# A change to a kernel

A Trainium2 kernel in raw Bass. Each change is traced through the code before it is run; then its result is given, and at the end why.

## The inputs

From the reference program:

~~~python
kernel_name = 'mk_early_fusion_d1_tok_img1024_r4_a6e3a4'
~~~

The reference program's inputs, by name, type and shape:

~~~text
x: float32 [32, 3, 96, 96]
txt: float32 [32, 77, 256]
L0_tok_W: float32 [256, 768]
L0_tok_b: float32 [256]
L0_tok_cls_token: float32 [1, 1, 256]
L0_tok_pos_enc: float32 [1, 37, 256]
L0_attn_Wq: float32 [256, 1024]
L0_attn_Wk: float32 [256, 1024]
L0_attn_Wv: float32 [256, 1024]
L0_attn_Wo: float32 [1024, 256]
L0_ffn_router_w: float32 [256, 8]
L0_ffn_router_b: float32 [8]
L0_ffn_w1: float32 [8, 256, 1024]
L0_ffn_b1: float32 [8, 1024]
L0_ffn_w2: float32 [8, 1024, 256]
L0_ffn_b2: float32 [8, 256]
~~~

## The kernel

This version passes the check below. Parts that the changes do not touch are left out, as marked.

~~~python
from contextlib import ExitStack
import concourse.bass as bass
from concourse import mybir
F32 = mybir.dt.float32
F32R = mybir.dt.float32r
BF16 = mybir.dt.bfloat16
I32 = mybir.dt.int32
ALU = mybir.AluOpType
ACT = mybir.ActivationFunctionType
AX = mybir.AxisListType
B, CH, IMG = 32, 3, 96
PX = 16
# ... lines 13 to 15 left out
T = 1 + NP + TXT
D = 256
# ... lines 18 to 26 left out
GB = 4
G = B // GB
GT = GB * T
KC = D // 128
# ... lines 31 to 33 left out
HPX = PX // 2
ROW = 272
GATE0, ID = D, D + E
# ... lines 37 to 40 left out
XJOBS = [(k, part) for k in range(KC) for part in SLOT_PARTS]
# ... lines 42 to 44 left out
CONSTS, SMALL = 9, 64
PIX = 16 * 2 * CH * GB
TOKENS = 16 * (2 + GB)
assert CAP == CT * T and GT <= 512 and IMG == NPS * PX
def build(nc, x, txt, tokW, tok_b, cls_token, pos_enc, Wq, Wk, Wv, Wo,
          router_w, router_b, w1, b1, w2, b2, out, slots):
    ctx = ExitStack()
    with ctx:
# ... lines 53 to 77 left out
        wo_hi = place("wo_hi", [128, HP, D], F32R)
        wo_lo = place("wo_lo", [128, HP, D], F32R)
        embW = place("embW", [2 * PR, HPX, D])
        pix = place("pix", [2 * PR, GB, NPS, IMG])
        emb = place("emb", [2 * NP, 2, D])
        base = place("base", [T, D])
        hraw = place("hraw", [T, GB, D])
        xn = place("xn", [T, GB, D])
        hx = place("hx", [T, GB, D])
        h2 = place("h2", [T, GB, D])
        xT_hi = place("xT_hi", [128, KC, GT], F32R)
        xT_lo = place("xT_lo", [128, KC, GT], F32R)
        qT = place("qT", [128, 2, GT])
# ... lines 91 to 96 left out
        oT_hi = place("oT_hi", [128, HP, GT], F32R)
        oT_lo = place("oT_lo", [128, HP, GT], F32R)
        oT_end = used[0]
        x2T = place("x2T", [128, KC, GT])
        rows = place("rows", [T, GB, ROW])
# ... lines 102 to 105 left out
        st1 = place("st1", [T, GB, 6])
        mv1 = place("mv1", [T, GB, 2])
        ve1 = place("ve1", [T, GB])
        rstd1 = place("rstd1", [T, GB])
        st2 = place("st2", [T, GB, 6])
        mv2 = place("mv2", [T, GB, 2])
        ve2 = place("ve2", [T, GB])
        rstd2 = place("rstd2", [T, GB])
# ... lines 114 to 126 left out
        before = place("before", [T, GB + 1, E], BF16)
# ... lines 128 to 139 left out
        brow = place("brow", [T, D])
# ... lines 141 to 144 left out
        w2_hi = place("w2_hi", [128, MC, D], F32R)
        w2_lo = place("w2_lo", [128, MC, D], F32R)
        b2b = place("b2b", [T, E, D])
# ... lines 148 to 155 left out
        ysum = place("ysum", [T, CT, D])
        yout = place("yout", [T, CT, D])
# ... lines 158 to 160 left out
        bank = [psum(f"bank{i}") for i in range(3)]
# ... lines 162 to 164 left out
        ident_zero, ident_done = sem("ident_zero"), sem("ident_done")
        mask_zero, masks_done = sem("mask_zero"), sem("masks_done")
        upto_one, consts_done = sem("upto_one"), sem("consts_done")
        fill_done, base_zero, key_pad = sem("fill_done"), sem("base_zero"), sem("key_pad")
        tokW_in, b1_in, small_in = sem("tokW_in"), sem("b1_in"), sem("small_in")
        stage_a_in, stage_b_in = sem("stage_a_in"), sem("stage_b_in")
        stage_a_hi, stage_b_hi = sem("stage_a_hi"), sem("stage_b_hi")
        stage_a_lo, stage_b_lo = sem("stage_a_lo"), sem("stage_b_lo")
        pix_in, tokens_in = sem("pix_in"), sem("tokens_in")
        slots_cleared, out_set = sem("slots_cleared"), sem("out_set")
        filled = sem("filled")
        act_drained, dve_drained = sem("act_drained"), sem("dve_drained")
        x_hi = sem("x_hi")
        scores_done, max_done, bias_done = sem("scores_done"), sem("max_done"), sem("bias_done")
        exp_done, recip_done, normed = sem("exp_done"), sem("recip_done"), sem("normed")
        pT_done, pT_copied = sem("pT_done"), sem("pT_copied")
        o_done, o_hi, o_lo = sem("o_done"), sem("o_hi"), sem("o_lo")
        based, hx_done = sem("based"), sem("hx_done")
        stats1, moments1, vareps1, rstd1_done, xn_done = (sem(n) for n in ("stats1", "moments1", "vareps1", "rstd1_done", "xn_done"))
        stats2, moments2, vareps2, rstd2_done, xn2_done = (sem(n) for n in ("stats2", "moments2", "vareps2", "rstd2_done", "xn2_done"))
        routed, lexp_done = sem("routed"), sem("lexp_done")
        dispatched = sem("dispatched")
        waits_passed = sem("waits_passed")
        b2_in, slots_in, meta_done = sem("b2_in"), sem("slots_in"), sem("meta_done")
        w1_hi_done, w1_lo_done, w2_hi_done, w2_lo_done = (sem(n) for n in ("w1_hi_done", "w1_lo_done", "w2_hi_done", "w2_lo_done"))
        w1_in, w2_in = sem("w1_in"), sem("w2_in")
        e_filled, gelu_done, hid_hi_done, hid_done = (sem(n) for n in ("e_filled", "gelu_done", "hid_hi_done", "hid_done"))
        xs_hi, xs_done, y_done, gated, added = (sem(n) for n in ("xs_hi", "xs_done", "y_done", "gated", "added"))
# ... lines 193 to 199 stand in the diff
        def body_jobs(first, last):
            jobs = []
            for n in range(PAIRS):
                if n < LAST_QK:
                    jobs.append(next_qk(n) + (("ad", "d")[n % 2],))
                if not last and n == AT_E:
                    jobs.append(("E", 0, "d"))
                if not first and n == AT_Y:
                    jobs += [("Y", 0, "a"), ("Y", 1, "d")]
                if not first and n == AT_L:
                    jobs.append(("L", 0, "d"))
                if not first and n == AT_C:
                    jobs.append(("C", 0, "d"))
            if not last:
                jobs += [("X", 0, "ad"), ("X", 1, "ad")]
                for b in range(GB):
                    jobs += [("V", 2 * b, "a"), ("V", 2 * b + 1, "d")]
            jobs += [("O", 0, "d"), ("O", 1, "d")]
            if not last:
                jobs += [("Q", 0, "d"), ("K", 0, "ad"), ("Q", 1, "d")]
            return jobs
        START_JOBS = []
        seen = {}
        for name, by in START:
            START_JOBS.append((name, seen.get(name, 0), by))
            seen[name] = seen.get(name, 0) + 1
        END_JOBS = [("Y", 0, "a"), ("Y", 1, "d"), ("L", 0, "d"), ("C", 0, "d")]
        FIRST, STEADY, LAST = body_jobs(True, False), body_jobs(False, False), body_jobs(False, True)
        def count(jobs, engine=None):
# ... lines 229 to 236 left out
        def sequence(g):
            if isinstance(g, int) and g == 0:
                return START_JOBS + FIRST, len(START_JOBS)
            own = LAST if isinstance(g, int) and g == G - 1 else STEADY
            prev = START_JOBS + FIRST + STEADY
            return prev + own, len(prev)
        class Jobs:
            def __init__(self, where):
                if isinstance(where, str) and where == "start":
                    self.seq, self.at, self.g = START_JOBS, 0, None
                elif isinstance(where, str):
                    self.seq = START_JOBS + FIRST + STEADY * (G - 2) + LAST + END_JOBS
                    self.at, self.g = len(self.seq) - len(END_JOBS), None
                else:
                    self.seq, self.at = sequence(where)
                    self.g = where
            def index(self, name, k):
                for i in range(self.at, len(self.seq)):
                    if self.seq[i][:2] == (name, k):
                        return i
                raise KeyError((name, k))
            def bank(self, name, k):
                return bank[self.index(name, k) % len(bank)]
            def total(self, i, engine=None):
                own = count(self.seq[self.at:i + 1], engine) if i >= self.at else -count(self.seq[i + 1:self.at], engine)
                if self.g is None:
                    return count(self.seq[:i + 1], engine)
                return before_body(self.g, engine) + own
            def last_before(self, name, k):
                return max(i for i in range(self.at) if self.seq[i][:2] == (name, k))
            def filled(self, name, k):
                return self.total(self.index(name, k))
            def emptied(self, i):
                sems = {"a": act_drained, "d": dve_drained}
                return [(sems[e], self.total(i, e)) for e in self.seq[i][2]]
            def drained(self, name, k):
                return self.emptied(self.index(name, k))
            def bank_free(self, name, k):
                i = self.index(name, k) - len(bank)
                return self.emptied(i) if i >= 0 else []
        NF, NX = 2 * MC, len(XJOBS)
        EJ = NF + NX + CT
        ebanks = bank + o_bank
        def ebank(j):
            return ebanks[j % EB]
        def e_count(e, j, last=False):
# ... lines 283 to 297 left out
        def attention_over(eng):
            eng.wait_ge(dispatched, 16 * TOPK * B)
            eng.wait_ge(out_set, 16 * G)
        @block.sync
        def _(sp):
            def load_pixels(g):
                for q in range(2):
                    for c in range(CH):
                        w = IMG - q * HPX
                        p0 = 2 * PX * c + q
                        for b in range(GB):
                            src = x[bass.ds(GB * g + b, 1), c, :, q * HPX:IMG].rearrange("b (n r) w -> r (b n) w", r=PX)
                            sp.dma_start(pix[p0:p0 + 2 * PX - 1:2, b, :, 0:w], src).then_inc(pix_in, 16)
            def load_text(g):
                sp.dma_start(hraw[1 + NP:T, :, :], txt[bass.ts(g, GB)].rearrange("b t d -> t b d")).then_inc(tokens_in, 16)
                sp.dma_start(hraw[0:1, :, :], cls_token.broadcast_to([1, GB, D])).then_inc(tokens_in, 16)
            def place_patches():
                for b in range(GB):
                    p0 = (b % 2) * NP
                    sp.dma_start(hraw[1:1 + NP, b, :], emb[p0:p0 + NP, b // 2, :]).then_inc(tokens_in, 16)
            def set_out(g):
                sp.dma_start(out[bass.ts(g, GT), :].rearrange("(b t) d -> t b d", t=T), h2[:, :, :]).then_inc(out_set, 16)
            sp.dma_start(tok_raw[:, :, :], tokW.rearrange("(c p) f -> p c f", p=128)).then_inc(tokW_in, 16)
            load_pixels(0)
            load_text(0)
            sp.dma_start(b1_raw[:, :], b1.rearrange("e (m p) -> (e m) p", p=128)).then_inc(b1_in, 16)
            sp.dma_start(stage_b[:, :].rearrange("p (c n) -> p c n", c=KC), Wq.rearrange("(c p) n -> p c n", p=128)).then_inc(stage_b_in, 16)
            sp.wait_ge(fill_done, 2)
            for e in range(E):
                sp.dma_start(slots[e * CAP:(e + 1) * CAP, :].rearrange("(t p) r -> p t r", p=T), fill[:, :, :]).then_inc(slots_cleared, 16)
            sp.dma_start(out[B * T:B * T + CAP, :].rearrange("(t p) r -> p t r", p=T), fill[:, :, 0:D]).then_inc(slots_cleared, 16)
            jobs = Jobs("start")
            wait_all(sp, jobs.drained("E", 0))
            place_patches()
            sp.wait_ge(filled, jobs.filled("E", 0))
            load_pixels(1)
            sp.wait_ge(stage_b_lo, 1)
            sp.dma_start(stage_b[:, :].rearrange("p (c n) -> p c n", c=HP), Wo.rearrange("(c p) n -> p c n", p=128)).then_inc(stage_b_in, 16)
# ... lines 336 to 342 stand in the diff
                    set_out(g - 1)
                if not last:
                    wait_all(sp, jobs.drained("E", 0))
                    place_patches()
                if not last and not (isinstance(g, int) and g == G - 2):
                    sp.wait_ge(filled, jobs.filled("E", 0))
                    load_pixels(g + 2)
            body(0, first=True)
            with sp.Fori(1, G - 2) as g:
                body(g)
            body(G - 2)
            body(G - 1, last=True)
            jobs = Jobs(G - 1)
            wait_all(sp, jobs.drained("O", 1))
            set_out(G - 1)
            sp.wait_ge(stage_a_lo, 2)
            sp.wait_ge(stage_b_lo, 2)
            def load_w1(e):
                sp.dma_start(stage_a[:, :].rearrange("p (c n) -> p c n", c=KC), w1[bass.ds(e, 1)].rearrange("e (c p) n -> p (e c) n", p=128)).then_inc(w1_in, 16)
            def load_w2(e):
                sp.dma_start(stage_b[:, :].rearrange("p (c n) -> p c n", c=MC), w2[bass.ds(e, 1)].rearrange("e (c p) n -> p (e c) n", p=128)).then_inc(w2_in, 16)
            def load_slots(e):
                sp.dma_start(xs[:, :, :], slots[bass.ts(e, CAP), :].rearrange("(t p) r -> p t r", p=T)).then_inc(slots_in, 16)
            load_w1(0)
            load_w2(0)
            attention_over(sp)
            sp.dma_start(b2b[:, :, :], b2.rearrange("(o e) d -> o e d", o=1).broadcast_to([T, E, D])).then_inc(b2_in, 16)
            load_slots(0)
            sp.wait_ge(w1_lo_done, 4)
            load_w1(1)
            def expert(e, last=False):
                sp.wait_ge(meta_done, 2 * e + 2)
                if not last:
                    load_slots(e + 1)
                sp.wait_ge(w2_lo_done, 4 * e + 4)
                if not last:
                    load_w2(e + 1)
                if not last and not (isinstance(e, int) and e == E - 2):
                    sp.wait_ge(w1_lo_done, 4 * e + 8)
                    load_w1(e + 2)
            with sp.Fori(0, E - 2) as e:
# ... lines 384 to 386 left out
            sp.wait_ge(added, 16 * CT * E)
        @block.gpsimd
        def _(pool):
            def after(*waits):
                wait_apart(pool, *waits)
            pool.memset(ident[:, :], 0.0).then_inc(ident_zero, 1)
            pool.wait_ge(ident_zero, 1)
            pool.affine_select(out=ident[:, :], in_=ident[:, :], compare_op=ALU.not_equal, fill=1.0, base=0,
                               pattern=[[-1, 128]], channel_multiplier=1).then_inc(ident_done, 1)
            pool.memset(fill[:, :, :], 0.0).then_inc(fill_done, 1)
            pool.memset(base[:, :], 0.0).then_inc(base_zero, 1)
            pool.memset(brow[:, :], 0.0).then_inc(base_zero, 1)
            pool.wait_ge(fill_done, 1)
            pool.iota(fill[:, :, ID:ID + 1], pattern=[[T, CT], [1, 1]], base=B * T, channel_multiplier=1,
                      allow_small_or_imprecise_dtypes=True).then_inc(fill_done, 1)
            pool.memset(mask[:, :], 0.0).then_inc(mask_zero, 1)
            pool.memset(upto[:, :], 1.0).then_inc(mask_zero, 1)
            pool.memset(ones[:, :], 1.0).then_inc(consts_done, 1)
            pool.memset(neg_half[:, :], -0.5).then_inc(consts_done, 1)
            pool.memset(rows[:, :, :], 0.0).then_inc(consts_done, 1)
            pool.memset(before[:, 0, :], 0.0).then_inc(consts_done, 1)
            pool.wait_ge(mask_zero, 2)
            pool.affine_select(out=mask[:, :], in_=mask[:, :], compare_op=ALU.is_ge, fill=NEG, base=0,
                               pattern=[[-1, T]], channel_multiplier=1).then_inc(consts_done, 1)
            pool.affine_select(out=upto[:, :], in_=upto[:, :], compare_op=ALU.is_ge, fill=0.0, base=0,
                               pattern=[[1, T]], channel_multiplier=-1).then_inc(consts_done, 1)
            pool.iota(io8[:, :, :], pattern=[[0, GB], [1, E]], base=-E, channel_multiplier=0,
                      allow_small_or_imprecise_dtypes=True).then_inc(consts_done, 1)
            pool.iota(tokid[:, :], pattern=[[T, GB]], base=0, channel_multiplier=1,
# ... lines 416 to 424 stand in the diff
                after((vareps, k + 1))
                pool.tensor_tensor(out_t[:, :], ve[:, :], neg_half[:, :], ALU.pow).then_inc(done, 1)
            def dispatch(k, i):
                after((routed, ROUTE_STEPS * (k + 1)), (slots_cleared, 16 * (E + 1)))
# ... lines 429 to 456 stand in the diff
                            dispatch(g - 1, i)
            body(0, first=True)
            with pool.Fori(1, G - 1) as g:
                body(g)
            body(G - 1, last=True)
            rstd(G - 1, moments2, vareps2, rstd2_done, mv2, ve2, rstd2)
            for i in range(TOPK * GB):
                dispatch(G - 1, i)
            def split_w2(e):
                after((w2_in, 16 * e + 16))
                if not (isinstance(e, int) and e == 0):
                    after((e_filled, e_count(e, -1)))
                for k in range(4):
                    c = slice(2 * k, 2 * k + 2)
                    stage = stage_b[:, :].rearrange("p (c n) -> p c n", c=MC)
                    pool.tensor_copy(w2_hi[:, c, :], stage[:, c, :]).then_inc(w2_hi_done, 1)
                    after((w2_hi_done, 4 * e + k + 1))
                    pool.tensor_tensor(w2_lo[:, c, :], stage[:, c, :], w2_hi[:, c, :].bitcast(F32), ALU.subtract).then_inc(w2_lo_done, 1)
            def add_results(e):
                for t in range(CT):
                    after((y_done, CT * e + t + 1))
                    if t == 0:
                        if isinstance(e, int) and e == 0:
                            after((slots_cleared, 16 * (E + 1)))
                        else:
                            after((added, 16 * CT * e))
                    pool.tensor_scalar(yout[:, t, :], ysum[:, t, :], gate[:, t:t + 1], 1.0, ALU.mult, ALU.mult).then_inc(gated, 1)
                    after((gated, CT * e + t + 1))
                    pool.indirect_dma_start(out, bass.IndirectOffsetOnAxis(ap=dest[:, t:t + 1], axis=0),
                                            yout[:, t, :], None, compute_op=ALU.add).then_inc(added, 16)
# ... lines 487 to 493 left out
        def _(act):
            act.dma_start(stage_a[:, :].rearrange("p (c n) -> p c n", c=KC), Wv.rearrange("(c p) n -> p c n", p=128)).then_inc(stage_a_in, 16)
            act.dma_start(router_sb[:, :, :], router_w.rearrange("(c p) e -> p c e", p=128)).then_inc(small_in, 16)
            act.dma_start(router_bb[:, :, :], router_b.rearrange("(o b e) -> o b e", o=1, b=1).broadcast_to([T, GB, E])).then_inc(small_in, 16)
            act.wait_ge(base_zero, 2)
            act.dma_start(base[0:1 + NP, :], pos_enc[0, :, :]).then_inc(small_in, 16)
            act.dma_start(brow[1:1 + NP, :], tok_b.rearrange("(o d) -> o d", o=1).broadcast_to([NP, D])).then_inc(small_in, 16)
            def drain(jobs, name, k, dst, src, **kw):
                act.wait_ge(filled, jobs.filled(name, k))
                act.activation(dst, src, ACT.Copy, **kw).then_inc(act_drained, 1)
            def drain_x(jobs, k):
                drain(jobs, "X", k, xT_hi[:, k, :], jobs.bank("X", k)[:, 0:GT])
            def drain_k(jobs, c):
                drain(jobs, "K", c, kT[0:DK, c % 2, :, 0, :], jobs.bank("K", c)[0:DK, 0:GT].rearrange("p (b t) -> p b t", b=GB))
            def drain_v(jobs, b):
                drain(jobs, "V", 2 * b, vv[:, b, 0:512], jobs.bank("V", 2 * b)[0:T, :])
            def drain_y(jobs):
                drain(jobs, "Y", 0, x2T[:, 0, :], jobs.bank("Y", 0)[:, 0:GT])
            jobs = Jobs("start")
            for k in range(4):
                drain(jobs, "W", k, embW[:, 2 * k:2 * k + 2, :], jobs.bank("W", k)[0:2 * PR, :].rearrange("p (j d) -> p j d", j=2))
# ... lines 515 to 533 left out
            def body(g, first=False, last=False):
                jobs = Jobs(g)
                for n in range(PAIRS + 3):
# ... lines 537 to 547 left out
                    if not first and n == AT_Y + 1:
# ... lines 549 to 557 left out
                    if not first and n == AT_L + 2:
# ... lines 559 to 568 left out
            with act.Fori(1, G - 1) as g:
                body(g)
            body(G - 1, last=True)
            drain_y(Jobs("end"))
            router_exp(G - 1)
            def split_w1(k):
                c = slice(k % 2 * 512, k % 2 * 512 + 512)
# ... lines 576 to 600 left out
                first_layer(e, first)
                if not last:
                    drain_slots(e + 1)
                    next_w1(e)
            expert(0, first=True)
            with act.Fori(1, E - 1) as e:
                expert(e)
            expert(E - 1, last=True)
        @block.vector
        def _(dve):
            def split_low(lo, whole, hi, done):
                dve.tensor_tensor(lo, whole, hi.bitcast(F32), ALU.subtract).then_inc(done, 1)
            def drain(jobs, name, k, dst, src):
                dve.wait_ge(filled, jobs.filled(name, k))
                dve.tensor_copy(dst, src).then_inc(dve_drained, 1)
            def drain_x(jobs, k):
                dve.wait_ge(filled, jobs.filled("X", k))
                dve.wait_ge(act_drained, jobs.total(jobs.index("X", k), "a"))
                split_low(xT_lo[:, k, :], jobs.bank("X", k)[:, 0:GT], xT_hi[:, k, :], dve_drained)
            def drain_q(jobs, c):
                drain(jobs, "Q", c, qT[:, c % 2, :], jobs.bank("Q", c)[:, 0:GT])
            def drain_k(jobs, c):
                drain(jobs, "K", c, kT[DK:128, c % 2, :, 1, :], jobs.bank("K", c)[DK:128, 0:GT].rearrange("p (b t) -> p b t", b=GB))
            def drain_v(jobs, b):
                drain(jobs, "V", 2 * b + 1, vv[:, b, 512:1024], jobs.bank("V", 2 * b + 1)[0:T, :])
            def drain_o(jobs, g, k):
                dve.wait_ge(filled, jobs.filled("O", k))
                if not (isinstance(g, int) and g == 0):
# ... lines 629 to 637 stand in the diff
                i.then_inc(done, 1)
            def normalise(b, dst, src, mv, rstd, done):
                dve.tensor_scalar(dst, src, mv[:, b, 0:1], rstd[:, b:b + 1], ALU.subtract, ALU.mult).then_inc(done, 1)
            def drain_e(jobs):
                drain(jobs, "E", 0, emb[:, :, :], jobs.bank("E", 0)[0:2 * NP, :].rearrange("p (k d) -> p k d", k=2))
            dve.memset(kT[:, :, :, :, :], 0.0).then_inc(key_pad, 1)
            jobs = Jobs("start")
            drain(jobs, "B", 0, b1T[:, :], jobs.bank("B", 0)[:, 0:E * MC])
# ... lines 646 to 653 stand in the diff
            for b in range(GB):
                normalise(b, xn[:, b, :], hraw[:, b, :], mv1, rstd1, xn_done)
            for k in range(KC):
                drain_x(jobs, k)
            for b in range(GB):
                drain_v(jobs, b)
            dve.wait_ge(stage_a_hi, 2)
            split_low(wqkv_lo[:, :, HD:2 * HD], stage_a[:, :].rearrange("p (c n) -> p c n", c=KC), wqkv_hi[:, :, HD:2 * HD], stage_a_lo)
            drain_q(jobs, 0)
            dve.wait_ge(key_pad, 1)
            drain_k(jobs, 0)
            drain_q(jobs, 1)
            dve.wait_ge(stage_b_hi, 2)
            split_low(wo_lo[:, :, :], stage_b[:, :].rearrange("p (c n) -> p c n", c=HP), wo_hi[:, :, :], stage_b_lo)
            dve.wait_ge(consts_done, CONSTS)
            def over_experts(ap):
                return ap[:, :, None].broadcast_to([T, GB, E])
            def route(jobs, k, part):
                at = [ROUTE_STEPS * k + sum(ROUTE_PARTS[:part])]
                made = [0]
                def step(ins):
                    ins.then_inc(routed, 1)
                    made[0] += 1
                def latest():
                    dve.wait_ge(routed, at[0] + made[0])
                if part == 0:
                    dve.wait_ge(filled, jobs.filled("L", 0))
                    dve.tensor_tensor(lg[:, :, :], jobs.bank("L", 0)[0:T, 0:GB * E].rearrange("p (b e) -> p b e", e=E),
                                      router_bb[:, :, :], ALU.add).then_inc(dve_drained, 1)
# ... lines 683 to 686 left out
                if part == 1:
                    dve.wait_ge(lexp_done, k + 1)
                    step(dve.tensor_reduce(es[:, :], ex[:, :, :], AX.X, ALU.add))
# ... lines 690 to 692 left out
                    step(dve.tensor_tensor(rows[:, :, GATE0:GATE0 + E], ex[:, :, :], over_experts(er), ALU.mult))
                    step(dve.tensor_copy(rows[:, :, ID:ID + 1].rearrange("p b o -> p (b o)"), tokid[:, :]))
                    latest()
                    step(dve.tensor_scalar(tokid[:, :], tokid[:, :], float(GT), None, ALU.add))
                if part in (2, 3):
                    i = part - 2
                    gates = rows[:, :, GATE0:GATE0 + E] if i == 0 else g2[:, :, :]
                    if i == 1:
                        step(dve.scalar_tensor_tensor(out=g2[:, :, :], in0=oh[:, 0], scalar=-2.0, in1=rows[:, :, GATE0:GATE0 + E],
                                                      op0=ALU.mult, op1=ALU.add))
                        latest()
                    step(dve.tensor_reduce(gmax[:, :], gates, AX.X, ALU.max))
                    latest()
                    step(dve.tensor_tensor(eq[:, :, :], gates, over_experts(gmax), ALU.is_equal))
                    latest()
                    step(dve.tensor_tensor(te[:, :, :], eq[:, :, :], io8[:, :, :], ALU.mult))
                    latest()
                    step(dve.tensor_reduce(pick[:, i, :], te[:, :, :], AX.X, ALU.min))
                    latest()
                    step(dve.tensor_tensor(oh[:, i], io8[:, :, :], over_experts(pick[:, i, :]), ALU.is_equal))
                    latest()
                if part == 4:
                    step(dve.tensor_tensor(chosen[:, :, :], oh[:, 0], oh[:, 1], ALU.add))
                    for b in range(GB):
                        latest()
                        step(dve.tensor_tensor(before[:, b + 1, :], before[:, b, :], chosen[:, b, :], ALU.add))
                if part == 5:
                    dve.wait_ge(filled, jobs.filled("C", 0))
                    step(dve.tensor_copy(before[:, 0, :], before[:, GB, :]))
                    dve.tensor_tensor(po_[:, :, :, :], oh[:, :, :, :], jobs.bank("C", 0)[0:T, 0:GB * E].rearrange("p (o b e) -> p o b e", o=1, e=E).broadcast_to([T, TOPK, GB, E]),
                                      ALU.mult).then_inc(dve_drained, 1)
                    dve.wait_ge(dve_drained, jobs.drained("C", 0)[0][1])
                    step(dve.tensor_reduce(ps_[:, :, :], po_[:, :, :, :], AX.X, ALU.add))
                    latest()
                    step(dve.scalar_tensor_tensor(out=sl0[:, :, :], in0=pick[:, :, :], scalar=float(CAP), in1=ps_[:, :, :],
                                                  op0=ALU.mult, op1=ALU.add))
                    step(dve.tensor_scalar(over[:, :, :], ps_[:, :, :], float(CAP), OUT_OF_RANGE, ALU.is_gt, ALU.mult))
                    latest()
# ... lines 731 to 743 stand in the diff
                for n in range(PAIRS + 3):
                    if n < PAIRS:
                        wait_apart(dve, (scores_done, pair(g, n + 1)))
                        for i in range(4):
                            m = dve.tensor_tensor_reduce(sm[:, n % 2, i, :], score_bank[n % 2][0:T, i * T:(i + 1) * T], mask[:, :],
                                                         1.0, NEG, ALU.add, ALU.max, mx[:, n % 2, i:i + 1])
                        m.then_inc(max_done, 1)
                        dve.wait_ge(max_done, pair(g, n + 1))
                        dve.tensor_scalar(nb[:, n % 2, :], mx[:, n % 2, :], -SCALE, None, ALU.mult).then_inc(bias_done, 1)
                    if 1 <= n <= PAIRS:
                        dve.wait_ge(exp_done, pair(g, n))
                        dve.reciprocal(rc[:, (n - 1) % 4, :], rs[:, (n - 1) % 4, :]).then_inc(recip_done, 1)
                    if 1 <= n <= LAST_QK:
                        name, c = next_qk(n - 1)
                        (drain_k if name == "K" else drain_q)(jobs, c)
                    if 3 <= n:
                        m = n - 3
# ... lines 761 to 776 stand in the diff
                                drain_x(jobs, k)
# ... lines 778 to 792 stand in the diff
                    drain_q(jobs, 0)
                    drain_k(jobs, 0)
                    drain_q(jobs, 1)
                if not first:
                    wait_apart(dve, (dispatched, 16 * TOPK * GB * g))
            body(0, first=True)
            with dve.Fori(1, G - 1) as g:
                body(g)
# ... lines 801 to 808 stand in the diff
            def w1_low(e):
                for k in range(4):
                    c = slice(k % 2 * 512, k % 2 * 512 + 512)
                    dve.wait_ge(w1_hi_done, 4 * e + k + 1)
                    split_low(w1_lo[:, k // 2, c], stage_a[:, :].rearrange("p (c n) -> p c n", c=KC)[:, k // 2, c], w1_hi[:, k // 2, c], w1_lo_done)
            def drain_slots(e):
                for i, (k, (t0, nt)) in enumerate(XJOBS):
                    dve.wait_ge(xs_hi, NX * e + i + 1)
                    split_low(xsT_lo[:, k, t0 * T:(t0 + nt) * T], ebank(NF + i)[:, 0:nt * T],
                              xsT_hi[:, k, t0 * T:(t0 + nt) * T], xs_done)
            def first_layer(e, first=False):
                for j in range(NF):
                    m, i = divmod(j, 2)
                    s, w = SPLIT_N[0] * i, SPLIT_N[i]
                    if j == 6:
                        if not first:
                            wait_apart(dve, (added, 16 * CT * e))
                        dve.tensor_copy(gate[:, :], xs[:, :, bass.ds(GATE0 + e, 1)].rearrange("p t o -> p (t o)")).then_inc(meta_done, 1)
                        dve.tensor_copy(dest[:, :], xs[:, :, ID:ID + 1].rearrange("p t o -> p (t o)")).then_inc(meta_done, 1)
                    dve.wait_ge(gelu_done, NF * e + j + 1)
                    dve.tensor_copy(hid_hi[:, m, s:s + w], gl[:, j % 4, 0:w]).then_inc(hid_hi_done, 1)
                    dve.wait_ge(hid_hi_done, NF * e + j + 1)
                    split_low(hid_lo[:, m, s:s + w], gl[:, j % 4, 0:w], hid_hi[:, m, s:s + w], hid_done)
            def second_layer(e, last=False):
                for t in range(CT):
                    j = NF + NX + t
                    dve.wait_ge(e_filled, e_count(e, j, last))
                    dve.tensor_tensor(ysum[:, t, :], ebank(j)[0:T, 0:D],
                                      b2b[:, bass.ds(e, 1), :].rearrange("p o d -> p (o d)"), ALU.add).then_inc(y_done, 1)
# ... lines 838 to 853 left out
        def _(pe):
            def claim(jobs, name, k):
                wait_all(pe, jobs.bank_free(name, k))
                return jobs.bank(name, k)
            def embed(jobs):
                dst = claim(jobs, "E", 0)
                for k in range(2):
                    tokens = pix[:, 2 * k:2 * k + 2, :, :].rearrange("p b n w -> p (b n w)").rearrange("p (t j) -> p t j", j=PX)
                    for j in range(HPX):
                        m = pe.matmul(dst[0:2 * NP, k * D:(k + 1) * D], tokens[:, :, j], embW[:, j, :], start=(j == 0), stop=(j == HPX - 1))
                m.then_inc(filled, 1)
            def transpose_tokens(jobs, name, src, k):
                dst = claim(jobs, name, k)
                for b in range(GB):
                    m = pe.transpose(dst[:, b * T:(b + 1) * T], src[:, b, k * 128:(k + 1) * 128], ident[0:T, 0:T])
                m.then_inc(filled, 1)
            def project(jobs, name, c):
                dst = claim(jobs, name, c)[:, 0:GT]
# ... lines 872 to 876 left out
            def project_v(jobs, i):
                b, half = divmod(i, 2)
                dst = claim(jobs, "V", i)[0:T, :]
                col = 2 * HD + half * 512
# ... lines 881 to 884 left out
            def project_o(jobs, i):
                dst = claim(jobs, "O", i)
                for b in (2 * i, 2 * i + 1):
                    for c in range(HP):
                        m = halves(dst[0:T, (b % 2) * D:(b % 2 + 1) * D],
# ... lines 890 to 892 left out
            jobs = Jobs("start")
            pe.wait_ge(ident_done, 1)
            pe.wait_ge(tokW_in, 16)
            for k in range(4):
                dst = claim(jobs, "W", k)
                for j in (2 * k, 2 * k + 1):
                    for dc in range(KC):
                        src = tok_raw[:, dc, :].rearrange("p (r j) -> p j r", j=HPX)[:, j]
                        o = (j % 2) * D + dc * 128
                        m = pe.transpose(dst[0:2 * PR, o:o + 128], src, ident[:, :])
# ... lines 903 to 909 left out
            for k in range(KC):
                pe.wait_ge(xn_done, GB)
                transpose_tokens(jobs, "X", xn, k)
# ... lines 913 to 922 left out
            pe.wait_ge(consts_done, CONSTS)
            pe.wait_ge(small_in, SMALL)
            pe.wait_ge(key_pad, 1)
            def scores(g, n, jobs, first):
                c, b0 = n // 2, 2 * (n % 2)
                if b0 == 0:
                    for name in ("Q", "K"):
                        early = c == 0 or (name, c) == ("Q", 1)
                        wait_all(pe, jobs.emptied(jobs.last_before(name, c) if early else jobs.index(name, c)))
# ... lines 932 to 955 left out
            def logits(jobs):
                wait_all(pe, jobs.drained("Y", 0) + jobs.drained("Y", 1))
                dst = claim(jobs, "L", 0)
                for b in range(GB):
                    for c in range(KC):
                        m = pe.matmul(dst[0:T, b * E:(b + 1) * E], x2T[:, c, b * T:(b + 1) * T], router_sb[:, c, :], start=(c == 0), stop=(c == KC - 1))
# ... lines 962 to 967 left out
            def body(g, first=False, last=False):
                jobs = Jobs(g)
                for k in (2 * GB - 2, 2 * GB - 1):
                    wait_all(pe, jobs.emptied(jobs.last_before("V", k)))
                for n in range(PAIRS + 3):
# ... lines 973 to 980 left out
                    if not last:
                        if n == AT_E:
                            pe.wait_ge(pix_in, PIX * (g + 2))
                            embed(jobs)
                        if n == PAIRS:
                            pe.wait_ge(xn_done, GB * (g + 2))
                            for k in range(KC):
                                transpose_tokens(jobs, "X", xn, k)
# ... lines 989 to 993 left out
                    if not first:
                        if n == AT_Y:
                            pe.wait_ge(xn2_done, GB * g)
                            for k in range(KC):
                                transpose_tokens(jobs, "Y", rows, k)
                        if n == AT_L:
                            logits(jobs)
                        if n == AT_C:
# ... lines 1002 to 1010 left out
            with pe.Fori(1, G - 1) as g:
                body(g)
            body(G - 1, last=True)
            jobs = Jobs("end")
            pe.wait_ge(xn2_done, GB * G)
            for k in range(KC):
                transpose_tokens(jobs, "Y", rows, k)
            logits(jobs)
            count_places(jobs, G - 1)
            def wait_bank(e, j, first=False, last=False):
# ... lines 1021 to 1026 left out
                elif i < 0:
                    pe.wait_ge(y_done, CT * e + (i + 1))
                elif i < NF:
                    pe.wait_ge(gelu_done, NF * e + i + 1)
                elif i < NF + NX:
# ... lines 1032 to 1051 left out
            def second_layer(e, last=False):
                pe.wait_ge(hid_done, NF * (e + 1))
                pe.wait_ge(w2_lo_done, 4 * (e + 1))
                for t in range(CT):
                    j = NF + NX + t
                    wait_bank(e, j, last=last)
                    for m_ in range(MC):
                        m = halves(ebank(j)[0:T, 0:D], (hid_hi[:, m_, t * T:(t + 1) * T], hid_lo[:, m_, t * T:(t + 1) * T]),
# ... lines 1060 to 1074 left out
def kernel(**inputs):
# ... lines 1076 to 1084 left out
    out = nc.dram_tensor("out_dram", (B * T + CAP, D), F32, kind="ExternalOutput").ap()
# ... lines 1086 to 1088 left out
    return r.results[0]["out_dram"][0:B * T].reshape(B, T, D)
~~~

## The check

Each version is built for the chip and then run in the instruction-level simulator with its race detector on. The run must end, and the outputs must be finite and agree with the reference within bounds. A version can fail by a data race, a semaphore race, a deadlock, NaN or inf, wrong values, a read of memory that it has not written, or a refusal by the build. The simulator fills memory that was never written with NaN and refuses most reads of bytes that still belong to an earlier tile. The race detector takes semaphore waits and drains, with what follows from them, as order. Queue order serves between TensorE's matmuls and transposes, except in the row-tile case below; on another engine it does not order a compute instruction's write after an earlier compute instruction's read, whatever the distance. It also counts as data races, when nothing orders them, two engines on one PSUM bank and 32-partition quadrant, reads included; two matmuls from different row tiles of one tiling mode into one bank and quadrant; and two Pool instructions in which different Q7 cores both read or both write the same 16 partitions, the cores being counted from each operand's start partition. A wait on an engine's compute instruction covers its earlier compute instructions. Most reads of SBUF or PSUM bytes last written under another tensor's name are refused, padding included.

## Change 1, to the kernel above

~~~diff
--- before.py
+++ after.py
@@ -193,7 +193,7 @@
         block = ctx.enter_context(nc.Block())
         START = ([("W", "a")] * 4 + [("B", "d"), ("E", "d")] + [("X", "ad")] * 2
                  + [("V", "a"), ("V", "d")] * GB + [("Q", "d"), ("K", "ad"), ("Q", "d")])
-        AT_E, AT_Y, AT_L, AT_C = 1, 5, 6, 13
+        AT_E, AT_Y, AT_L, AT_C = 1, 7, 8, 15
         LAST_QK = PAIRS - 3
         def next_qk(n):
             return "KQ"[n % 2], n // 2 + 1 + n % 2
@@ -336,7 +336,7 @@
             def body(g, first=False, last=False):
                 jobs = Jobs(g)
                 if not last:
-                    sp.wait_ge(hx_done, g + 1)
+                    sp.wait_ge(hx_done, 2 * g + 2)
                     load_text(g + 1)
                 if not first:
                     wait_all(sp, jobs.emptied(jobs.last_before("O", 1)))
@@ -416,9 +416,11 @@
                       allow_small_or_imprecise_dtypes=True).then_inc(consts_done, 1)
             pool.wait_ge(small_in, SMALL)
             pool.tensor_tensor(base[0:1 + NP, :], base[0:1 + NP, :], brow[0:1 + NP, :], ALU.add).then_inc(consts_done, 1)
-            def add_base(g):
-                after((tokens_in, TOKENS * (g + 1)), (consts_done, CONSTS))
-                pool.tensor_tensor(hraw[:, :, :], hraw[:, :, :], base[:, None, :].broadcast_to([T, GB, D]), ALU.add).then_inc(based, 1)
+            def add_base(g, half):
+                if half == 0:
+                    after((tokens_in, TOKENS * (g + 1)), (consts_done, CONSTS))
+                b = slice(2 * half, 2 * half + 2)
+                pool.tensor_tensor(hraw[:, b, :], hraw[:, b, :], base[:, None, :].broadcast_to([T, 2, D]), ALU.add).then_inc(based, 1)
             def rstd(k, moments, vareps, done, mv, ve, out_t):
                 after((moments, k + 1))
                 pool.tensor_scalar(ve[:, :], mv[:, :, 1], EPS, 1.0, ALU.add, ALU.mult).then_inc(vareps, 1)
@@ -429,28 +431,30 @@
                 b, j = divmod(i, TOPK)
                 pool.indirect_dma_start(slots, bass.IndirectOffsetOnAxis(ap=slot[:, j, b:b + 1], axis=0),
                                         rows[:, b, :], None, bounds_check=E * CAP - 1, oob_is_err=False).then_inc(dispatched, 16)
-            add_base(0)
+            add_base(0, 0)
+            add_base(0, 1)
             rstd(0, moments1, vareps1, rstd1_done, mv1, ve1, rstd1)
             def body(g, first=False, last=False):
                 for n in range(PAIRS + 1):
-                    if n == 0:
-                        if first:
-                            after((xn_done, GB))
-                        else:
-                            jobs = Jobs(g)
-                            after((xn_done, GB * (g + 1)), *jobs.emptied(jobs.last_before("O", 1)))
-                        pool.tensor_tensor(hx[:, :, :], hraw[:, :, :], xn[:, :, :], ALU.add).then_inc(hx_done, 1)
                     if n >= 1:
                         m = n - 1
                         after((recip_done, pair(g, n)))
                         for i in range(4):
                             p = pool.tensor_scalar(pr[:, m % 4, i, :], pr[:, m % 4, i, :], rc[:, m % 4, i:i + 1], 1.0, ALU.mult, ALU.mult)
                         p.then_inc(normed, 1)
-                    if n == 3 and not first:
+                    if n in (0, 1):
+                        if first and n == 0:
+                            after((xn_done, GB))
+                        elif n == 0:
+                            jobs = Jobs(g)
+                            after((xn_done, GB * (g + 1)), *jobs.emptied(jobs.last_before("O", 1)))
+                        b = slice(2 * n, 2 * n + 2)
+                        pool.tensor_tensor(hx[:, b, :], hraw[:, b, :], xn[:, b, :], ALU.add).then_inc(hx_done, 1)
+                    if n == 4 and not first:
                         rstd(g - 1, moments2, vareps2, rstd2_done, mv2, ve2, rstd2)
-                    if n == 5 and not last:
-                        add_base(g + 1)
-                    if n == 7 and not last:
+                    if n in (6, 7) and not last:
+                        add_base(g + 1, n - 6)
+                    if n == 11 and not last:
                         rstd(g + 1, moments1, vareps1, rstd1_done, mv1, ve1, rstd1)
                     if n == PAIRS and not first:
                         for i in range(TOPK * GB):
@@ -629,9 +633,9 @@
                     dve.wait_ge(out_set, 16 * g)
                 dve.tensor_tensor(h2[:, 2 * k:2 * k + 2, :], jobs.bank("O", k)[0:T, :].rearrange("p (b d) -> p b d", b=2),
                                   hx[:, 2 * k:2 * k + 2, :], ALU.add).then_inc(dve_drained, 1)
-            def moments(k, src, st, mv, stats, done):
-                for b in range(GB):
-                    dve.bn_stats(st[:, b, :], src[:, b, :]).then_inc(stats, 1)
+            def statistics(b, src, st, stats):
+                dve.bn_stats(st[:, b, :], src[:, b, :]).then_inc(stats, 1)
+            def moments(k, st, mv, stats, done):
                 wait_apart(dve, (stats, GB * k + GB))
                 for b in range(GB):
                     i = dve.bn_aggr(mv[:, b, :], st[:, b, :])
@@ -646,8 +650,10 @@
             drain_e(jobs)
             dve.wait_ge(stage_a_hi, 1)
             split_low(wqkv_lo[:, :, 2 * HD:], stage_a[:, :].rearrange("p (c n) -> p c n", c=KC), wqkv_hi[:, :, 2 * HD:], stage_a_lo)
-            dve.wait_ge(based, 1)
-            moments(0, hraw, st1, mv1, stats1, moments1)
+            dve.wait_ge(based, 2)
+            for b in range(GB):
+                statistics(b, hraw, st1, stats1)
+            moments(0, st1, mv1, stats1, moments1)
             dve.wait_ge(stage_b_hi, 1)
             split_low(wqkv_lo[:, :, 0:HD], stage_b[:, :].rearrange("p (c n) -> p c n", c=KC), wqkv_hi[:, :, 0:HD], stage_b_lo)
             dve.wait_ge(rstd1_done, 1)
@@ -731,13 +737,9 @@
                     step(dve.scalar_tensor_tensor(out=slot[:, :, :], in0=sl0[:, :, :], scalar=float(E * CAP - 1), in1=over[:, :, :],
                                                   op0=ALU.add, op1=ALU.add))
                 assert made[0] == ROUTE_PARTS[part], (part, made)
-            def second_norm(k, part):
-                if part == 0:
-                    moments(k, h2, st2, mv2, stats2, moments2)
-                else:
-                    dve.wait_ge(rstd2_done, k + 1)
-                    for b in range(GB):
-                        normalise(b, rows[:, b, 0:D], h2[:, b, :], mv2, rstd2, xn2_done)
+            def normalise_rows(k, b):
+                dve.wait_ge(rstd2_done, k + 1)
+                normalise(b, rows[:, b, 0:D], h2[:, b, :], mv2, rstd2, xn2_done)
             ROUTE_AT = {AT_L + 1: (0,), AT_L + 3: (1,), AT_L + 4: (2,), AT_L + 5: (3,), AT_L + 6: (4,), AT_C + 1: (5,)}
             def body(g, first=False, last=False):
                 jobs = Jobs(g)
@@ -761,16 +763,34 @@
                         c, b = m // 2, 2 * (m % 2)
                         dve.wait_ge(o_hi, pair(g, m + 1))
                         split_low(oT_lo[:, c, b * T:(b + 2) * T], o_bank[m % 2][:, 0:2 * T], oT_hi[:, c, b * T:(b + 2) * T], o_lo)
+                    if not first:
+                        if n in (1, 2):
+                            for b in (2 * (n - 1), 2 * (n - 1) + 1):
+                                statistics(b, h2, st2, stats2)
+                        if n == 3:
+                            moments(g - 1, st2, mv2, stats2, moments2)
+                        if n in (5, 6):
+                            for b in (2 * (n - 5), 2 * (n - 5) + 1):
+                                normalise_rows(g - 1, b)
+                        if n == AT_Y + 1:
+                            drain(jobs, "Y", 1, x2T[:, 1, :], jobs.bank("Y", 1)[:, 0:GT])
+                        for part in ROUTE_AT.get(n, ()):
+                            route(jobs, g - 1, part)
                     if not last:
                         if n == AT_E + 1:
                             drain_e(jobs)
-                        if n == 6:
-                            dve.wait_ge(based, g + 2)
-                            moments(g + 1, hraw, st1, mv1, stats1, moments1)
-                        if n == 11:
+                        if n == 8:
+                            dve.wait_ge(based, 2 * g + 4)
+                        if n in (8, 9):
+                            for b in (2 * (n - 8), 2 * (n - 8) + 1):
+                                statistics(b, hraw, st1, stats1)
+                        if n == 10:
+                            moments(g + 1, st1, mv1, stats1, moments1)
+                        if n == 12:
                             dve.wait_ge(rstd1_done, g + 2)
-                            dve.wait_ge(hx_done, g + 1)
-                            for b in range(GB):
+                            dve.wait_ge(hx_done, 2 * g + 2)
+                        if n in (12, 13):
+                            for b in (2 * (n - 12), 2 * (n - 12) + 1):
                                 normalise(b, xn[:, b, :], hraw[:, b, :], mv1, rstd1, xn_done)
                         if n == PAIRS:
                             for k in range(KC):
@@ -778,15 +798,6 @@
                         if n > PAIRS:
                             for b in range(2):
                                 drain_v(jobs, 2 * (n - PAIRS - 1) + b)
-                    if not first:
-                        if n == 1:
-                            second_norm(g - 1, 0)
-                        if n == 4:
-                            second_norm(g - 1, 1)
-                        if n == AT_Y + 1:
-                            drain(jobs, "Y", 1, x2T[:, 1, :], jobs.bank("Y", 1)[:, 0:GT])
-                        for part in ROUTE_AT.get(n, ()):
-                            route(jobs, g - 1, part)
                 for k in range(2):
                     drain_o(jobs, g, k)
                 if not last:
@@ -801,8 +812,11 @@
             body(G - 1, last=True)
             jobs = Jobs("end")
             dve.wait_ge(dve_drained, jobs.total(jobs.at - 1, "d"))
-            second_norm(G - 1, 0)
-            second_norm(G - 1, 1)
+            for b in range(GB):
+                statistics(b, h2, st2, stats2)
+            moments(G - 1, st2, mv2, stats2, moments2)
+            for b in range(GB):
+                normalise_rows(G - 1, b)
             drain(jobs, "Y", 1, x2T[:, 1, :], jobs.bank("Y", 1)[:, 0:GT])
             for part in range(6):
                 route(jobs, G - 1, part)
~~~

### Trace

1. The hunks in order.
   - Job constants: AT_Y 5→7, AT_L 6→8, AT_C 13→15. This moves Y, L and C in `body_jobs`.
   - SP: `load_text` waits `hx_done` at 2g+2.
   - Pool: `add_base` is split into two halves (`hraw`, `based`).
   - Pool body: `hx` is split over n=0,1 and placed after the `pr` scaling. rstd2 goes to n=4, add_base to n=6,7, rstd1 to n=11.
   - DVE helpers: `moments` is split into `statistics` and `moments` (st1/st2, mv1/mv2). The start section uses `based` 2.
   - DVE: `second_norm` becomes `normalise_rows`.
   - DVE body: the `not first` block now stands before the `not last` block, with new step numbers.
   - DVE end: the same helpers, unrolled over b.

2. Sizes. V reads halves of 512 and `stage_b` is viewed with c=HP for Wo. The pair index is `c, b = m // 2, 2 * (m % 2)`, two pairs per c. With HD=1024 and HP=8, PAIRS=16 and LAST_QK=13. AT_C=15 lies inside `range(PAIRS)`, so the C job is still created, and `AT_C + 1`=16 lies inside `range(PAIRS + 3)`. PAIRS itself is in a left-out line; the old steps 13 and 11 fit this value.

3. Bank sequence. Old steady order: ...QK5,Y0,Y1,QK6,L,QK7...QK12,C,X0. New: ...QK7,Y0,Y1,QK8,L,QK9...QK12,C,X0. The job count per body is the same, so the rotation by three banks is unchanged across bodies. QK8 reuses QK7's bank, L reuses Y0's, QK9 reuses Y1's and QK11 reuses L's. Formerly QK6 reused QK5's in the same pattern and with the same parity, so QK7 is "d" only, as QK5 was. C is still directly between QK12 and X0.

4. Does the DVE drain order still match job order? The counts in `emptied` depend on it.
   - n=2: QK1, then E. Jobs at n=1 are QK1,E.
   - n=8: QK7, then Y1. Jobs at n=7 are QK7,Y0,Y1.
   - n=9: QK8 from `next_qk(n - 1)`, then L in route part 0.
   - n=16: part 5 drains C through `po_`, then X0 and X1.

   With AT_C+1=16 the old block order would have drained X before C; the moved `if not first:` block puts C first. Inside part 5, `dve.wait_ge(dve_drained, jobs.drained("C", 0)[0][1])` counts, of this body's jobs, only QK, E, Y1, L and C, all issued by then. This is consistent.

5. Y/L/C dependencies. `normalise_rows` runs at n=5,6, and PE at n=7 waits `xn2_done, GB * g`. Y1 is drained on DVE and Y0 on ScalarE at n=8. Logits is on PE n=8, part 0 on DVE n=9, router_exp on ScalarE n=10, and parts 1–4 on DVE 11–14. Then C is on PE 15, part 5 on DVE 16, and dispatch on Pool n=16 after `(routed, ROUTE_STEPS * (k + 1))`. The offsets from AT_L are the old ones.

   Can C at PE 15 and part 5 at DVE 16 cycle? C needs part 4 (DVE 14). V0 (PE 17) reuses C's bank, freed at DVE 16. X0 and X1 reuse QK11's and QK12's. Before part 5, DVE 16 waits `o_hi` of pair 13, whose PE work stands no later than step 16, and X there waits only xn from DVE 13 and banks already free. No cycle.

6. Second norm. Does `statistics` on `h2` at n=1 read after the drain_o write? DVE passes `dve.wait_ge(max_done, pair(g, n + 1))` on its own later compute instruction, and a wait on an engine's compute instruction covers its earlier compute instructions. The Trainium skill warns that a same-engine read after write needs a semaphore; this wait supplies one.

   `moments` at n=3 waits stats2 GB*k+GB. With k=g-1=0 that is 4, and n=1,2 add exactly 4. Pool rstd2 at n=4 needs only DVE 3 and recip of DVE 4; DVE 5 waits rstd2_done g. The `h2` reads end at n=6, and drain_o comes after many self-waits. Closed.

7. `hx`. In body 0, n=0 waits xn_done 4. Later bodies wait GB*(g+1) and the last O1 drain, which is the last `hx` read. The n=1 half adds no wait but follows n=0's on the same queue. It stands after `after((recip_done, pair(g, n)))`, which needs DVE 1. The total after body g is 2g+2, which is what SP and DVE wait.

   Does drain_o in the last body still have an order after `hx`, with no `hx_done` wait there? The O fill needs attention output from pairs whose `normed` increments (m≥1) come after the n=1 `hx` on Pool; waiting on those covers it. Before, any pair served; now pairs from m=1 on do, and all sixteen feed O. Ordered.

8. `hraw`. SP overwrites it only after `hx_done` 2g+2, so both Pool reads are finished. Those in turn followed xn_done, which covers the DVE reads of the old contents. `place_patches` comes after that wait on SP as well.

   add_base half 0 at Pool n=6 waits TOKENS*(g+2); half 1 at n=7 follows that wait and touches other columns. Both start at partition 0, so each Q7 core keeps its own partitions. The broadcast operand `[T, 2, D]` matches the slice.

9. `based`: the start gives 2 and DVE waits 2. Body g adds two, total 2g+4, awaited at n=8. Pool n=7 needs recip of DVE 7 and tokens. Tokens need SP, which needs hx_done (Pool 1) and the E drain (DVE 2). No cycle. For the late body with g=G-2 the same numbers hold; g=G-1 issues no add_base and no wait.

10. First norm. Statistics at 8,9 and moments at 10 waiting stats1 4(g+1)+4: body 0 waits 8, start 4 plus 4. Pool rstd1 at n=11 needs DVE 10 and recip 11; DVE 12 waits rstd1_done g+2. The `xn` writes at 12,13 follow hx_done 2g+2, so Pool's reads of `xn` are over. PE transposes at n=16 after xn_done GB*(g+2), the eighth increment for g=0.

    For st1 and mv1 the previous body's reads lie behind max_done self-waits. Pool's mv1 read lies behind rstd1_done.

11. `rows`. Writes at n=5,6 follow the previous body's end wait `(dispatched, 16 * TOPK * GB * g)`, which covers the scatter reads. `emb` is rewritten at DVE 2 of the next body, after `based` at n=8 has proved the place_patches DMAs complete through tokens_in.

12. SP: `set_out(g-1)` now follows a later hx_done (Pool n=1). The drain_o that waits out_set 16g comes at the body's end, so it does not feed back. `load_pixels` is unaffected.

13. End section: `dve.wait_ge(dve_drained, jobs.total(jobs.at - 1, "d"))` orders the O1 write of `h2` before statistics. moments waits stats2 GB*G; rstd(G-1) on Pool waits moments2 G. normalise_rows four times gives xn2_done GB*G, which PE waits. `rows` was released by dispatched for G-1 groups.

14. Operands and space: no buffer is added. Every new slice is of an existing tile with its own writer, and the ops keep engines and dtypes. Left-out PE and ScalarE lines could hold a wait on `based` or `hx_done`; none printed does.

15. Weighing: no fault was found. The riskiest access is part 5's C drain at n=16 beside the X drains. It closes because the moved `if not first:` block precedes `if n == PAIRS:`. The next riskiest is `hx` in the last body, closed by the later `normed` increments. The forecast is that the check passes.

Verdict before the run: it passes the check (chance of passing: 89 in 100).

### Result

The version passed the check.

## Why change 1 passed

A near version failed with a data race:

~~~text
RaceCondition: Single-core race (core 0)
READ(po__110) without proper synchronization with prior op WRITE(po__110) which is DVE instruction #482, but this READ is only synchronized with DVE instructions through #479.
Prior Instruction I-2923 : DVE TensorTensor out=[dt.float32@po__110_set:[[64, 114], [1, 64]]] in=[dt.float32@oh_107_set:[[64, 114], [1, 64]], dt.float32@bank2_set:[[512, 114], [0, 2], [1, 32]]] op=AluOpType.mult  update:S[dve_drained]++1
Current Instruction I-2927 : DVE TensorReduce wait:S[dve_drained]>=R[DVE_tmp_2924] out=[dt.float32@ps__111_set:[[8, 114], [1, 8]]] in=[dt.float32@po__110_set:[[64, 114], [8, 8], [1, 8]]] op=AluOpType.add axis=AxisListType.X  update:S[routed]++1
~~~

From that version to this one:

~~~diff
--- before.py
+++ after.py
@@ -764,4 +764,17 @@
                         dve.wait_ge(o_hi, pair(g, m + 1))
                         split_low(oT_lo[:, c, b * T:(b + 2) * T], o_bank[m % 2][:, 0:2 * T], oT_hi[:, c, b * T:(b + 2) * T], o_lo)
+                    if not first:
+                        if n in (1, 2):
+                            for b in (2 * (n - 1), 2 * (n - 1) + 1):
+                                statistics(b, h2, st2, stats2)
+                        if n == 3:
+                            moments(g - 1, st2, mv2, stats2, moments2)
+                        if n in (5, 6):
+                            for b in (2 * (n - 5), 2 * (n - 5) + 1):
+                                normalise_rows(g - 1, b)
+                        if n == AT_Y + 1:
+                            drain(jobs, "Y", 1, x2T[:, 1, :], jobs.bank("Y", 1)[:, 0:GT])
+                        for part in ROUTE_AT.get(n, ()):
+                            route(jobs, g - 1, part)
                     if not last:
                         if n == AT_E + 1:
@@ -786,17 +799,4 @@
                             for b in range(2):
                                 drain_v(jobs, 2 * (n - PAIRS - 1) + b)
-                    if not first:
-                        if n in (1, 2):
-                            for b in (2 * (n - 1), 2 * (n - 1) + 1):
-                                statistics(b, h2, st2, stats2)
-                        if n == 3:
-                            moments(g - 1, st2, mv2, stats2, moments2)
-                        if n in (5, 6):
-                            for b in (2 * (n - 5), 2 * (n - 5) + 1):
-                                normalise_rows(g - 1, b)
-                        if n == AT_Y + 1:
-                            drain(jobs, "Y", 1, x2T[:, 1, :], jobs.bank("Y", 1)[:, 0:GT])
-                        for part in ROUTE_AT.get(n, ()):
-                            route(jobs, g - 1, part)
                 for k in range(2):
                     drain_o(jobs, g, k)
~~~

With `AT_C` at 15, `ROUTE_AT` puts route part 5 at n=16, the trip in which DVE also drains X under `if n == PAIRS:`. Part 5 reads `po_` back after `dve.wait_ge(dve_drained, jobs.drained("C", 0)[0][1])`. That value is counted from the job list, where C stands before both X jobs. It covers the `po_` write only if DVE issues the C drain before the X drains, since `drain_x` also increments `dve_drained` through `split_low`.

This version keeps the two orders equal: the `if not first:` block stands ahead of `if not last:`.

The near version has that block after it. The two X drains then raise `dve_drained` first, and the wait for C's value is met before the multiply has finished. The message names this pair: the `po_` write is DVE instruction #482, and the `TensorReduce` read is synchronized only through #479.

The deciding rule is in the code: a counted wait covers the intended drain only when the engine issues that drain no later than its place in the job order. The Trainium skill adds that on VectorE a read after a write on the same engine needs a semaphore. In the kernel before the change, `AT_C` was 13, so part 5 ran at n=14, before the X drains.

On a chip. No chip run of this version is shown, and a pass in the simulator leaves that open.

The trace in hindsight. The forecast was right. Step 4 decided it: "the old block order would have drained X before C", closed by the moved block; the near version's run confirms that consequence.

Step 3 holds: QK5 and QK7 are the jobs that `body_jobs` appends at n=5 and n=7, and `("ad", "d")[n % 2]` gives "d" for both, so QK7 is drained by DVE alone, as QK5 was.

Step 2 inferred PAIRS=16 from the printed slices and views, because the line that defines it is left out. Step 14's doubt about unseen waits on `based` or `hx_done` is settled for the simulator by the pass.

To carry over. When job positions move in a kernel whose waits are counts over a job list, compare each engine's issue order within every trip with the list's order, above all where two drains newly fall in the same trip.
